# A change to a kernel

A Trainium2 kernel in raw Bass. Each change is traced through the code before it is run; then its result is given, and at the end why.

## The inputs

The reference program's inputs, by name, type and shape:

~~~text
L0_attn_a_h: float32 [8, 512, 128]
L0_attn_a_Wqvk: float32 [128, 384]
L0_attn_a_Wo: float32 [128, 128]
L0_attn_b_Wq: float32 [128, 128]
L0_attn_b_bq: float32 [128]
L0_attn_b_Wdown: float32 [128, 32]
L0_attn_b_bdown: float32 [32]
L0_attn_b_Wup: float32 [32, 256]
L0_attn_b_bup: float32 [256]
L0_attn_b_Wout: float32 [128, 128]
L0_attn_b_bout: float32 [128]
L0_ffn_gate_w: float32 [128, 24]
L0_ffn_gate_b: float32 [24]
L0_ffn_w1: float32 [24, 128, 512]
L0_ffn_b1: float32 [24, 512]
L0_ffn_w2: float32 [24, 512, 128]
L0_ffn_b2: float32 [24, 128]
~~~

## The kernel

This version passes the check below. Parts that the changes do not touch are left out, as marked.

~~~python
import math
from contextlib import ExitStack
import concourse.bass as bass
from concourse import mybir
F32 = mybir.dt.float32
BF16 = mybir.dt.bfloat16
I32 = mybir.dt.int32
ALU = mybir.AluOpType
ACT = mybir.ActivationFunctionType
AX = mybir.AxisListType
P = 128
D = 128
BATCH, SEQ = 8, 512
TILES = BATCH * SEQ // P
TPB = SEQ // P
H, HD = 16, 8
QUADS = H // 4
UNITS = BATCH * QUADS
STEPS = 10
# ... lines 20 to 23 left out
QS_RING, KT_RING, V_RING = 4, 4, 12
RING = 2 * TPB
# ... lines 26 to 28 left out
HEADW = 64
# ... lines 30 to 32 left out
NE, FF = 24, 512
FC = FF // P
GT = 4
TOKENS = TILES * P
REGION = TOKENS + P
DUMMY = NE * REGION
ROW_W = D + 2
# ... lines 40 to 49 stand in the diff
    with ctx:
        def sb(name, shape, dt=F32):
            return ctx.enter_context(nc.sbuf_tensor(name, shape, dt))
        def ps(name, shape, dt=F32):
# ... lines 54 to 60 stand in the diff
        IDF = sb("IDF", [P, P])
        IDB = sb("IDB", [P, P], BF16)
# ... lines 63 to 77 left out
        KT = sb("KT", [P, KT_RING, 2, TPB, P], BF16)
# ... lines 79 to 82 left out
        PT = sb("PT", [P, PT_SLOTS, SEQ])
# ... lines 84 to 100 left out
        MEAN = sb("MEAN", [P, RING, 2])
# ... lines 102 to 109 left out
        IOTA_J = sb("IOTA_J", [ROW_TILES, 1])
        DEST = sb("DEST", [P, TILES, 2], I32)
        FIRST = sb("FIRST", [P, GT, NE])
        RANKS = sb("RANKS", [P, GT, NE])
        MSK = sb("MSK", [P, GT, NE], BF16)
        TOP = sb("TOP", [P, 2, GT])
# ... lines 116 to 130 stand in the diff
        B1 = sb("B1", [P, NE * FC])
        W2 = sb("W2", [P, NE, FC * D])
        B2R = sb("B2R", [P, NE * D])
        YB = sb("YB", [P, 2, D])
        XI = sb("XI", [P, STEP, ROW_W])
        XI_I, XG_I = (x.bitcast(I32) for x in (XI[:, :, :], XG[:, :, :, :, :]))
        XIT = sb("XIT", [D, 2, P])
        weights = PT[:, :, :].rearrange("p s t -> p (s t)")
        in_keys = weights[:, 0:STEP * FF]
        W1 = in_keys.rearrange("p (a n) -> p a n", a=STEP)
        HT = QT[:, :, :, :, :].rearrange("p a g s t -> p (a g s t)").bitcast(F32).rearrange("p (a c t) -> p a c t", a=2, c=FC)
# ... lines 142 to 148 stand in the diff
        f_refill = sem("f_refill")
        f_stat = sem("f_stat")
        f_var = sem("f_var")
# ... lines 152 to 160 left out
        f_eps = sem("f_eps")
# ... lines 162 to 166 left out
        r_xadd = sem("r_xadd")
# ... lines 168 to 170 left out
        r_link = sem("r_link")
# ... lines 172 to 179 left out
        e_link = sem("e_link")
        e_flat = sem("e_flat")
# ... lines 182 to 187 left out
        f_load = [sem(f"f_load{i}") for i in range(STEP)]
        f_xiT = sem("f_xiT")
        f_xit = sem("f_xit")
        f_up = sem("f_up")
        f_gelu = sem("f_gelu")
# ... lines 193 to 206 stand in the diff
        BD_B = sb("BD_B", [LATENT, 1])
        BU_W = sb("BU_W", [LATENT + 1, 2 * D])
# ... lines 209 to 211 left out
        QKR = in_keys[:, 0:16 * D].rearrange("p (a b h d) -> p a b h d", a=RING, b=2, h=H)
        VB = spent_qk[:, 0:8 * D].rearrange("p (a h d) -> p a h d", a=RING, h=H)
        PROD = weights[:, 8 * FF:16 * FF].rearrange("p (a h g d) -> p a h g d", a=2, h=H, g=H)
# ... lines 215 to 223 left out
        b_const = sem("b_const")
# ... lines 225 to 249 left out
        psG = banks[7]
# ... lines 251 to 254 left out
        LG, CAND = choice(0, GT, NE), choice(9 * NE, GT, NE)
# ... lines 256 to 258 left out
        psP, psF, psS = banks[0:2], banks[2], banks[4:6]
# ... lines 260 to 285 left out
        scoresB_done = sem("scoresB_done")
# ... lines 287 to 302 left out
        def wait(eng, semaphore, n):
            if not isinstance(n, int) or n > 0:
                eng.wait_ge(semaphore, n)
# ... lines 306 to 316 left out
        def over_steps(slot):
            for n in range((TPB - AHEAD) * STEPS, (UNITS + 9) * STEPS):
                slot(n, n // STEPS, n % STEPS)
        def unit(u):
            return 0 <= u < UNITS
        def ready(u):
            return min(max(u, 0), UNITS)
        def batches_added(u):
            return min(max((u - 2) // 4, 0), BATCH)
        def routes(n):
            return [(g, n - 40 * g - 60) for g in range(GROUPS) if 0 <= n - 40 * g - 60 < 80]
# ... lines 328 to 347 stand in the diff
            for e in range(0, NE, 6):
                sp.dma_start(places[e:e + 6, c * chunk:(c + 1) * chunk, :].rearrange("e (p a) w -> p e (a w)", p=P),
                             XI[:, :, :].rearrange("p a w -> p (a w)").unsqueeze(1).broadcast_to([P, 6, STEP * ROW_W])
                             ).then_inc(f_empty[c], 16)
            if c == GROUPS // 2 - 1:
                sp.dma_start(places[:, TOKENS:REGION, :].rearrange("e p w -> p e w")[:, 0:NE],
                             XI[:, 0:1, :].broadcast_to([P, NE, ROW_W])).then_inc(f_empty[c], 16)
                if ph == 0:
                    sp.dma_start(rows_in[DUMMY:DUMMY + P, :], XI[:, 0, :]).then_inc(f_empty[c], 16)
        def emptied(eng, ph, c):
            last = c == GROUPS // 2 - 1
            eng.wait_ge(f_empty[c], 16 * ((4 + last) * (ph + 1) + last))
# ... lines 360 to 366 stand in the diff
            for i in range(times):
                pe.matmul(bank[:, :], ZB[:, 0:P], ZB[:, :], start=True, stop=True)
        def tiles_at(x, T, count=1):
# ... lines 370 to 372 left out
        def group_stats(dve, n, T0, par, i):
            if i == 0:
                wait(dve, f_var, n)
            if i < 2:
                for t in range(2 * i, 2 * i + 2):
                    a = dve.bn_stats(STAT[:, t, :], row_at(X, T0 + t))
                if i == 1:
                    a.then_inc(f_stat, 1)
            if i == 2:
                dve.wait_ge(f_stat, n + 1)
            if i >= 2:
                a = dve.bn_aggr(MEAN[:, par * GT + i - 2, :], STAT[:, i - 2, :])
            if i == 5:
                a.then_inc(f_var, 1)
        def deviation(pool, n, stats, rsd, shift, var_done, power_done, done):
            pool.wait_ge(var_done, n + 1)
            pool.tensor_scalar(rsd, stats[:, :, 1], EPS, None, ALU.add).then_inc(power_done, 1)
            pool.tensor_scalar(shift, stats[:, :, 0], -1.0, None, ALU.mult).then_inc(power_done, 1)
# ... lines 391 to 393 left out
            pool.tensor_tensor(shift, shift, rsd, ALU.mult).then_inc(done, 1)
# ... lines 395 to 397 left out
        def add_eps(dve, n, stats, var_done, done):
            dve.wait_ge(var_done, n + 1)
            dve.tensor_scalar(stats[:, :, 0], stats[:, :, 0], -1.0, None, ALU.mult)
            dve.tensor_scalar(stats[:, :, 1], stats[:, :, 1], EPS, None, ALU.add).then_inc(done, 1)
        def power(pool, n, stats, rsd, shift, eps_done, power_done, done):
# ... lines 403 to 405 left out
            pool.tensor_tensor(shift, stats[:, :, 0], rsd, ALU.mult).then_inc(done, 1)
        def group_power(pool, n, par):
            group = slice(par * GT, (par + 1) * GT)
            power(pool, n, MEAN[:, group, :], RSD[:, group], SHIFT[:, group], f_eps, bf_pow, f_rstd)
        def route_power(pool, n):
            wait(pool, r_xg, n)
            wait(pool, r_xadd, n)
# ... lines 413 to 448 left out
        def route_copy(act, n):
            act.wait_ge(r_xT, n + 1)
            act.activation(XGT[:, :, :], psG[:, :].rearrange("p (t c) -> p t c", t=GT), ACT.Copy).then_inc(r_xTc, 1)
# ... lines 452 to 459 left out
        def linker(dve, done, base):
            count = [0]
            def link(ins):
                count[0] += 1
                ins.then_inc(done, 1)
                dve.wait_ge(done, base + count[0])
            return link
        def over_e(x):
            return x.unsqueeze(2).broadcast_to([P, GT, NE])
        def over_t(x):
            return x.unsqueeze(1).broadcast_to([P, GT, NE])
        def route_top(dve, n, i):
            k = 0 if i < 7 else 1
            wait(dve, r_link, R_LINKS * n + i)
# ... lines 474 to 490 left out
            a.then_inc(r_link, 1)
            if i == 8:
                dve.tensor_tensor(TDIF[:, :], TOP2, TOP[:, 0, :], ALU.subtract).then_inc(r_top, 1)
            if i == 11:
                dve.wait_ge(r_link, R_LINKS * n + 12)
                dve.tensor_tensor(MSK[:, :, :], O1H[0][:, :, :], O1H[1][:, :, :], ALU.add).then_inc(r_mask, 1)
# ... lines 497 to 499 left out
        def route_ranks(pe, n):
            pe.wait_ge(r_mask, n + 1)
            ranks = psG[:, GT * NE:(2 * GT + 1) * NE].rearrange("p (t e) -> p t e", e=NE)
            pe.matmul(ranks[:, 0:GT], UT[:, :], MSK[:, :, :], start=True, stop=False, skip_group_check=True)
            for b in range(GT):
                mm = pe.matmul(ranks[:, b + 1:GT + 1], ONESB[:, :], MSK[:, b:b + 1, :].broadcast_to([P, GT - b, NE]),
                               start=False, stop=(b == GT - 1), skip_group_check=True)
# ... lines 507 to 521 stand in the diff
                dve.wait_ge(r_g1, n + 1)
                dve.reciprocal(XG[:, par, :, 0, D], EXP1[:, :]).then_inc(r_g2, 1)
            if i == 2:
                for k in range(2):
                    c = dve.tensor_reduce(POSF[:, :, k], O1H[k][:, :, :], AX.X, ALU.add)
                c.then_inc(r_link, 1)
                dve.wait_ge(r_g2, n + 1)
                dve.tensor_tensor(XG[:, par, :, 1, D], EXPD[:, :], XG[:, par, :, 0, D], ALU.mult).then_inc(r_gate, 1)
            if i == 3:
                dve.tensor_copy(POS[:, par, :, :], POSF[:, :, :]).then_inc(r_pos, 1)
        def keep_more(dve, n):
            wait(dve, r_xadd, n)
            dve.wait_ge(r_rstd, n + 1)
            dve.tensor_scalar(RSG1[:, :], RSG[:, :], 1.0, None, ALU.add).then_inc(r_more, 1)
        def keep_scaled(act, n, T0):
# ... lines 537 to 539 left out
            a.then_inc(r_xadd, 1)
        def route_keep(eng, n, par, T0):
            eng.tensor_tensor(tiles_at(X, T0, GT), tiles_at(X, T0, GT), XG[:, par, :, 0, 0:D], ALU.add).then_inc(r_xadd, 1)
# ... lines 543 to 547 left out
        def route_send(pool, n, par, rows):
            if rows[0] == (0, 0):
                emptied(pool, n // GROUPS, n % GROUPS // 2)
            for t, k in rows:
# ... lines 552 to 576 stand in the diff
            def read(j0):
                eng.load(regs, table[0:1, j0:j0 + count])
                return [eng.snap(r, min_val=0, max_val=most) for r in regs]
            return read
        def read_ahead(eng, name, *tables):
            readers = [[numbers(eng, f"{name}{h}_{i}_", table, most) for i, (table, most) in enumerate(tables)]
                       for h in range(2)]
            def read(c):
                if c < ROW_TILES // STEP:
                    now[c % 2] = [r(STEP * c) for r in readers[c % 2]]
            return read
        def tile_number(j, i=0):
            return now[j // STEP % 2][i][j % STEP]
        def over_rows(body, read=None, back=READ_AT):
            if read:
                read(0)
            for j in range(ROW_TILES):
                if read and j % STEP == back:
                    read(j // STEP + 1)
                body(j, j % STEP)
        def per_buffer(ph, j, dmas):
            return 16 * dmas * (ph * (ROW_TILES // STEP) + j // STEP + 1)
        def sent_before(eng, ph, j, back):
# ... lines 600 to 611 stand in the diff
            def load_weights(j, u):
                e = tile_number(j, 0)
                sp.dma_start(W1[:, u, :], w1[bass.ds(e, 1), :, :].rearrange("a p n -> (a p) n")).then_inc(f_load[u], 16)
            def load_rows(j, u):
                r = tile_number(j, 1)
                sp.dma_start(XI[:, u, :], rows_in[bass.ds(r, P), :]).then_inc(f_load[u], 16)
            def load(j, u):
                sent_before(sp, ph, j, STEP)
                if j == STEP_FIRST:
                    for i in range(STEP_FIRST):
                        load_weights(i, i)
                    emptied(sp, ph, GROUPS // 2 - 1)
                    for par in range(2):
                        sp.wait_ge(r_scat[par], 16 * GT * GROUPS * (ph + 1))
                    for i in range(STEP_FIRST):
                        load_rows(i, i)
# ... lines 628 to 651 stand in the diff
                pool.wait_ge(f_y, base + j + 1)
                wait(pool, e_settled, base + j)
                pool.tensor_tensor(SETTLE[:, 0:1], ONE[:, :], ONE[:, :], ALU.mult).then_inc(e_settled, 1)
# ... lines 655 to 660 stand in the diff
                    pool.wait_ge(f_ys[i], 16 * (ROW_TILES // STEP))
                pool.memset(XI[:, :, :], 0.0).then_inc(f_refill, 1)
                pool.wait_ge(f_refill, 1)
                pool.iota(XI_I[:, :, D + 1], pattern=[[0, STEP]], base=NOWHERE, channel_multiplier=0).then_inc(f_refill, 1)
        def experts_act(act, ph):
            base = ph * ROW_TILES
            act.activation(WARM[:, :], ONE[:, :], ACT.Gelu)
            act.wait_ge(e_tables, ph + 1)
            act.wait_ge(w2_in, 16 * (NE // W2_EXPERTS + 1))
            def gelu(j, u):
                e = tile_number(j)
                act.wait_ge(f_up, base + j + 1)
# ... lines 673 to 675 left out
                a.then_inc(f_gelu, 1)
            over_rows(gelu, read_ahead(act, f"act_expert{ph}", (EJ, NE - 1)))
# ... lines 678 to 685 stand in the diff
                pe.wait_ge(f_load[u], per_buffer(ph, j, 2))
                pe.transpose(psXI[u % 2][:, 0:P], XI[:, u, 0:D], IDF[:, :]).then_inc(f_xiT, 1)
            def up(j, u):
                pe.wait_ge(f_xit, base + j + 1)
# ... lines 690 to 693 left out
            def down(j, u):
                e = tile_number(j)
                if j + 1 >= ROW_TILES:
                    pe.wait_ge(f_y, base + j - 1)
                pe.wait_ge(f_gelu, base + j + 1)
# ... lines 699 to 703 left out
            def body(j, u):
                if j + 1 < ROW_TILES:
                    up(j + 1, (u + 1) % STEP)
                if j + 2 < ROW_TILES:
                    turn(j + 2, (u + 2) % STEP)
                down(j, u)
            pe.wait_ge(e_flat, ph + 1)
            for i in range(2):
                mm = pe.matmul(psG[0:1, i * P:i * P + ROW_TILES], ERF[:, i:i + 1], IDF[0:ROW_TILES, 0:ROW_TILES],
# ... lines 713 to 715 left out
            pe.wait_ge(w2_in, 16 * (NE // W2_EXPERTS + 1))
            turn(0, 0)
# ... lines 718 to 730 stand in the diff
        def experts_dve(dve, ph):
            base = ph * ROW_TILES
            def xi_copy(j, u):
                dve.wait_ge(f_xiT, base + j + 1)
                dve.tensor_copy(XIT[:, u % 2, :], psXI[u % 2][:, 0:P]).then_inc(f_xit, 1)
            def gated(j, u):
                e = tile_number(j)
                dve.wait_ge(f_down, base + j + 1)
                dve.tensor_tensor(YB[:, u % 2, :], psY[u % 2][:, 0:D], B2R[:, bass.ds(e * D, D)], ALU.add).then_inc(f_biased, 1)
                sent_before(dve, ph, j, 4)
                dve.wait_ge(f_biased, base + j + 1)
                dve.tensor_scalar(Y[:, u % 4, :], YB[:, u % 2, :], XI[:, u, D:D + 1], None, ALU.mult).then_inc(f_y, 1)
            def body(j, u):
# ... lines 744 to 755 stand in the diff
        def attb_load(sp):
            for dst, src in ((BQ_W[:, :], Wq), (BQ_B[:, :], bq), (BD_W[:, :], Wdown), (BD_B[:, :], bdown),
                             (BU_W[0:LATENT, :], Wup), (BU_W[LATENT:LATENT + 1, :], bup), (BO_W[:, :], Wout),
                             (BO_B[:, :], bout)):
                sp.dma_start(dst, src).then_inc(b_w_in, 16)
        def attb_pool(pool):
            def products(T, s):
# ... lines 763 to 766 left out
                for a in range(0, H, heads):
                    pool.tensor_tensor(PROD[:, par, a:a + heads], q[:, a:a + heads].unsqueeze(2).broadcast_to([P, heads, H, HD]),
                                       k.unsqueeze(1).broadcast_to([P, heads, H, HD]), ALU.mult).then_inc(b_prod, 1)
# ... lines 770 to 783 stand in the diff
                    rows = [(t, k) for t in range(GT) for k in range(2)]
                    route_send(pool, GROUPS + g - 3, (g - 3) % 2, rows)
# ... lines 786 to 792 stand in the diff
                pe.wait_ge(b_xs, T + 1)
                wait(pe, b_v, T - 1)
                pe.transpose(psP[s % 2][:, 0:P], XS[:, s % 2, :], IDF[:, :]).then_inc(b_xsT, 1)
                if T < 4:
                    spin(pe, psF, SPIN_EXPS if T == 3 else SPIN_TURNED)
# ... lines 798 to 808 left out
            def turn_out(T, s):
                pe.wait_ge(b_wv, T + 1)
                wait(pe, b_x, T)
                pe.transpose(psF[:, 0:P], BWV[:, s % 2, :], IDF[:, :]).then_inc(b_wvT, 1)
            def project_out(T, s):
                pe.wait_ge(b_wvt, T + 1)
                pe.matmul(psF[:, 0:D], BWVT[:, s % 2, :], BO_W[:, :], start=True, stop=False)
                pe.matmul(psF[:, 0:D], ONER[:, :], BO_B[:, :], start=False, stop=True).then_inc(b_o, 1)
# ... lines 817 to 822 stand in the diff
                if half == 1:
                    mm.then_inc(b_sum, 1)
            def slot(T, s, g):
                if s % GT == 0 and routed(g - 3):
                    route_ranks(pe, GROUPS + g - 3)
                if exists(T - 1):
                    total(T - 1, (s - 1) % RING, 0)
# ... lines 830 to 846 left out
        def attb_act(act):
# ... lines 848 to 853 left out
            def copies(T, s):
# ... lines 855 to 858 left out
                act.activation(QKR[:, s, 0], ps_[:, 0:D].rearrange("p (h c) -> p h c", h=H), ACT.Copy, scale=float(HD) ** -0.5).then_inc(b_qk, 1)
# ... lines 860 to 874 left out
            def slot(T, s, g):
# ... lines 876 to 885 left out
                if exists(T - 2):
                    act.wait_ge(b_wvT, T - 1)
                    act.activation(BWVT[:, s % 2, :], psF[:, 0:P], ACT.Copy).then_inc(b_wvt, 1)
# ... lines 889 to 902 left out
        def attb_dve(dve):
            def tile_at(x, T):
                return x[:, bass.ds(T, 1), :].rearrange("p a d -> p (a d)")
            def slot(T, s, g):
                V = (s - 1) % RING
                if exists(T):
                    dve.wait_ge(b_prod, 4 * (T + 1))
                    wait(dve, b_ex, T - 1)
                    dve.tensor_reduce(ATT[:, s % 2], PROD[:, s % 2], AX.X, ALU.add).then_inc(b_att, 1)
                if exists(T):
                    dve.wait_ge(b_att, T + 1)
                    dve.tensor_reduce(AMX[:, s % 2, :], ATT[:, s % 2], AX.X, ALU.max, negate=True).then_inc(b_max, 1)
                if exists(T - 3):
                    dve.wait_ge(b_o, T - 2)
                    dve.tensor_tensor(tile_at(X, T - 3), tile_at(X, T - 3), psF[:, 0:D], ALU.add).then_inc(b_x, 1)
                if exists(T - 1):
                    dve.wait_ge(b_ex, T)
                    dve.tensor_reduce(ASUM[:, :], EX[V % 2], AX.X, ALU.add).then_inc(b_red2, 1)
                    wait(dve, b_sum, T - 2)
                    dve.tensor_tensor(PROD2[V % 2],
                                      EX[V % 2].rearrange("p h g -> p g h").unsqueeze(3).broadcast_to([P, H, H, HD]),
                                      VB[:, V].unsqueeze(2).broadcast_to([P, H, H, HD]), ALU.mult).then_inc(b_p2, 1)
# ... lines 925 to 927 left out
                if exists(T - 2):
# ... lines 929 to 931 left out
                    dve.tensor_tensor(BWV[:, s % 2, :].rearrange("p (h d) -> p h d", h=H),
                                      psS[s % 2][:, 0:D].rearrange("p (h d) -> p h d", h=H),
                                      ARS[:, s % 2, :].unsqueeze(2).broadcast_to([P, H, HD]), ALU.mult).then_inc(b_wv, 1)
# ... lines 935 to 943 stand in the diff
                        group_stats(dve, GROUPS + g + 2, GT * (g + 2), g % 2, i)
                    add_eps(dve, GROUPS + g + 2, MEAN[:, g % 2 * GT:g % 2 * GT + GT, :], f_var, f_eps)
# ... lines 946 to 951 left out
                if s % GT == 2 and routed(g - 1):
# ... lines 953 to 955 left out
                    add_eps(dve, GROUPS + g - 1, MEG, r_var, r_eps)
                if s % GT == 0 and routed(g - 2):
                    keep_more(dve, GROUPS + g - 2)
# ... lines 959 to 969 stand in the diff
        def _(sp):
            def load_batch(b):
                sp.dma_start(X[:, b * TPB:(b + 1) * TPB, :], h_v[:, b * TPB:(b + 1) * TPB, :]).then_inc(x_in[b], 16)
            load_batch(0)
            sp.dma_start(WQ[:, :], Wqvk).then_inc(w_in, 16)
            sp.dma_start(WO[:, :], Wo).then_inc(w_in, 16)
            for b in range(1, BATCH):
                load_batch(b)
            ffn_consts_sp(sp)
# ... lines 979 to 981 left out
            sp.dma_start(B1[:, :], b1).then_inc(w2_in, 16)
            attb_load(sp)
            sp.dma_start(B2R[:, :], b2.broadcast_to([P, NE * D])).then_inc(b2_in, 16)
            experts_sp(sp, 0)
            experts_sp(sp, 1)
            sp.wait_ge(out_sent, 16 * GROUPS)
        def split_parts(pool, u):
# ... lines 989 to 998 left out
            pool.tensor_tensor(qs[:, :, 0:3, :], spread(q, 3), ones(3), ALU.mult).then_inc(hi_done, 1)
            pool.tensor_tensor(ks[:, :, 2:5, :], spread(k, 3), ones(3), ALU.mult).then_inc(hi_done, 1)
            pool.wait_ge(hi_done, 2 * u + 2)
            pool.tensor_tensor(rq, q, qs[:, :, 2, :], ALU.subtract).then_inc(r1_done, 1)
            pool.tensor_tensor(rk, k, ks[:, :, 2, :], ALU.subtract).then_inc(r1_done, 1)
            pool.wait_ge(r1_done, 2 * u + 2)
            pool.tensor_tensor(qs[:, :, 3:6:2, :], spread(rq, 2), ones(2), ALU.mult).then_inc(mid_done, 1)
            pool.tensor_tensor(ks[:, :, 0:6:5, :], spread(rk, 2), ones(2), ALU.mult).then_inc(mid_done, 1)
            pool.wait_ge(mid_done, 2 * u + 2)
            pool.tensor_tensor(qs[:, :, 4, :], rq, qs[:, :, 5, :], ALU.subtract).then_inc(parts_done, 1)
            pool.tensor_tensor(ks[:, :, 1, :], rk, ks[:, :, 5, :], ALU.subtract).then_inc(parts_done, 1)
        def normalize(pool, T):
# ... lines 1011 to 1014 left out
            pool.tensor_scalar(XN[:, :], row_at(X, T), MEAN[:, r, 0:1], RSD[:, r:r + 1], ALU.subtract,
                               ALU.mult).then_inc(xn_done, 1)
        @block.gpsimd
        def _(pool):
            pool.memset(NHALF[:, :], -0.5).then_inc(const_a, 1)
            pool.memset(ONE[:, :], 1.0).then_inc(const_a, 1)
# ... lines 1021 to 1027 left out
            for m in (IDF, IDB):
                pool.affine_select(out=m[:, :], in_=m[:, :], compare_op=ALU.not_equal, fill=1.0, base=0,
                                   pattern=[[-1, P]], channel_multiplier=1).then_inc(const_ready, 1)
# ... lines 1031 to 1034 left out
            def mark(x, width, op, fill, base, step, by_row):
                pool.affine_select(out=x, in_=x, compare_op=op, fill=fill, base=base, pattern=[[step, width]],
                                   channel_multiplier=by_row).then_inc(const_ready, 1)
# ... lines 1038 to 1083 left out
        def _(pe):
# ... lines 1085 to 1119 left out
            def scoresA(n, u, k):
# ... lines 1121 to 1130 left out
                for i, (j, t, at) in enumerate(parts):
                    rows = slice(HEADW * (j % 2), HEADW * (j % 2) + K48)
# ... lines 1133 to 1135 left out
            def scoresB(m, u, k):
# ... lines 1137 to 1146 left out
                for i, (j, t, at) in enumerate(parts):
                    rows = slice(HEADW * (j % 2), HEADW * (j % 2) + K48 + 2)
# ... lines 1149 to 1151 left out
            def pv(u, piece):
                T0, slot0 = u // QUADS * TPB, u % 2 * STEPS
                pe.wait_ge(exp_done, STEPS * u + (4, 4, 8, 10)[piece])
# ... lines 1155 to 1219 left out
            def first_batch():
# ... lines 1221 to 1224 left out
                pe.wait_ge(w_in, 32)
                for T in range(TPB):
# ... lines 1227 to 1233 stand in the diff
            over_steps(slot)
            pe.wait_ge(x1_done, BATCH)
# ... lines 1236 to 1243 stand in the diff
        @block.scalar
        def _(act):
# ... lines 1246 to 1271 left out
            def kT_copy(u):
                act.wait_ge(kT_done, u + 1)
                act.activation(KT[:, u % KT_RING], psT, ACT.Copy).then_inc(kT_copied, 1)
            def exps(m, u, k):
                if k == 0:
                    wait(act, pv_done, u - 1)
                act.wait_ge(scoresB_done, m + 1)
                act.activation(PT[:, m % PT_SLOTS, :], psB[m % 2][:, :], ACT.Exp, scale=float(D) ** -0.5).then_inc(exp_done, 1)
# ... lines 1280 to 1317 left out
        def _(dve):
# ... lines 1319 to 1332 left out
            def m_parts(u):
                par, qs = u % 2, QS[:, u % QS_RING]
                m = NM[:, par].rearrange("p t h -> p (t h)")
                dve.wait_ge(max_done, STEPS * (u + 1))
                dve.tensor_reduce(NM[:, par, 2, :], PX[:, par, :, 0:3], AX.X, ALU.max, negate=True)
                dve.tensor_reduce(NM[:, par, 0, :], PX[:, par, :, 3:4], AX.X, ALU.max, negate=True).then_inc(nm_done, 1)
                dve.wait_ge(nm_done, u + 1)
                dve.wait_ge(qT_done, u + 1)
                dve.tensor_reduce(qs[:, :, K48], m.unsqueeze(2), AX.X, ALU.max).then_inc(m_hi_done, 1)
# ... lines 1342 to 1345 left out
                with nc.allow_low_precision(reason="the rest of the maximum behind its first bf16 part"):
                    dve.tensor_reduce(qs[:, :, K48 + 1], NMP[:, par].rearrange("p i t h -> p (t h) i"), AX.X,
                                      ALU.add).then_inc(m_done, 1)
            def weigh(u):
# ... lines 1350 to 1357 left out
                dve.tensor_tensor(WV[:, :, 32 * q:32 * q + 32].rearrange("p t (j d) -> p t j d", j=4), o[:, :, :, 0:HD],
                                  rs.unsqueeze(3).broadcast_to([P, TPB, 4, HD]), ALU.mult).then_inc(wv_done, 1)
            def add_attention(b):
                dve.wait_ge(wo_done, b + 1)
                dve.tensor_tensor(tiles_at(X, TPB * b, TPB), tiles_at(X, TPB * b, TPB),
                                  psM[:, :].rearrange("p (t c) -> p t c", t=TPB), ALU.add).then_inc(x1_done, 1)
            def slot(n, u, k):
# ... lines 1365 to 1374 left out
                for g in range(2, GROUPS):
                    j = n - STEPS * (4 * g - 9)
                    if j in LN_J:
# ... lines 1378 to 1382 left out
                        group_stats(dve, g, GT * g, g % 2, LN_J[j])
                for g, j in routes(n):
# ... lines 1385 to 1387 left out
                        route_stats(dve, g, GT * g, STATS_J[j])
                    if j in TOP_J:
# ... lines 1390 to 1395 stand in the diff
            dve.memset(LT[LATENT:LATENT + 1, :, :], 1.0).then_inc(b_const, 1)
            dve.wait_ge(x_in[0], 16)
            for i in range(6):
                group_stats(dve, 0, 0, 0, i)
            dve.memset(QS[:, :, :, :], 0.0).then_inc(const_v, 1)
            dve.memset(KS[:, :, :, 0:K48 + 2], 1.0).then_inc(const_v, 1)
            dve.memset(KS[:, :, :, K48 + 2:HEADW], 0.0).then_inc(const_v, 1)
            dve.wait_ge(x_in[1], 16)
# ... lines 1404 to 1421 stand in the diff
    import concourse.bacc as _bacc
    from concourse import mybir as _mybir
# ... lines 1424 to 1456 left out
~~~

## The check

Each version is built for the chip and then run in the instruction-level simulator with its race detector on. The run must end, and the outputs must be finite and agree with the reference within bounds. A version can fail by a data race, a semaphore race, a deadlock, NaN or inf, wrong values, a read of memory that it has not written, or a refusal by the build. The simulator fills memory that was never written with NaN and refuses most reads of bytes that still belong to an earlier tile. The race detector takes semaphore waits and drains, with what follows from them, as order. Queue order serves between TensorE's matmuls and transposes, except in the row-tile case below; on another engine it does not order a compute instruction's write after an earlier compute instruction's read, whatever the distance. It also counts as data races, when nothing orders them, two engines on one PSUM bank and 32-partition quadrant, reads included; two matmuls from different row tiles of one tiling mode into one bank and quadrant; and two Pool instructions in which different Q7 cores both read or both write the same 16 partitions, the cores being counted from each operand's start partition. A wait on an engine's compute instruction covers its earlier compute instructions. Most reads of SBUF or PSUM bytes last written under another tensor's name are refused, padding included.

## Change 1, to the kernel above

~~~diff
--- before.py
+++ after.py
@@ -40,10 +40,20 @@
 STEP = 8
 READ_AT = 4
 STEP_FIRST = 4
-SPIN_FETCH, SPIN_TURNED, SPIN_QUERIES, SPIN_EXPS = 48, 2, 2, 18
+SPIN_TURNED, SPIN_QUERIES, SPIN_EXPS = 2, 2, 18
 ROW_TILES = STEP * -(-((2 * TOKENS - NE) // P + NE) // STEP)
+GROUPS = TILES // GT
+CELLS = GROUPS * NE
+HEAD = CELLS - NE - 1
+def last_tile_of(g):
+    return (2 * (g + 1) * GT * P + NE * (P - 1)) // P - 1
+def fetch_at(g):
+    return last_tile_of(g) + STEP
+def combine_at(g):
+    return last_tile_of(g) + 6
+def send_at(g):
+    return fetch_at(g) + 7
 W2_EXPERTS = 6
-SEND_LAG = 3
 NOWHERE = 2 * 2 * TOKENS
 def hybrid_layer(nc, h, Wqvk, Wo, gate_w, gate_b, w1, w2pack, b1, b2, Wq, bq, Wdown, bdown, Wup, bup, Wout, bout, out):
     ctx = ExitStack()
@@ -54,7 +64,6 @@
             return ctx.enter_context(nc.psum_tensor(name, shape, dt))
         def sem(name):
             return ctx.enter_context(nc.semaphore(name))
-        GROUPS = TILES // GT
         X = sb("X", [P, TILES, D])
         NHALF = sb("NHALF", [P, GT])
         ONE = sb("ONE", [P, 1])
@@ -116,15 +125,18 @@
         TDIF = sb("TDIF", [P, GT])
         EXPD = sb("EXPD", [P, GT])
         EXP1 = sb("EXP1", [P, GT])
-        RUN0 = sb("RUN0", [P, NE])
-        RUN = sb("RUN", [P, NE])
+        RUNS = sb("RUNS", [P, GROUPS + 1, NE])
         POS = sb("POS", [P, 2, GT, 2], I32)
-        CE = sb("CE", [ROW_TILES, NE])
-        TI = sb("TI", [ROW_TILES, NE], I32)
-        TF = sb("TF", [ROW_TILES, NE])
-        TEND = sb("TEND", [ROW_TILES, NE])
-        ONES_E = sb("ONES_E", [ROW_TILES, NE])
-        CMP = sb("CMP", [ROW_TILES, NE])
+        spent_kt = KT[0:ROW_TILES, :, :, :, :].rearrange("p r g t c -> p (r g t c)").bitcast(F32)
+        def scratch(at, n):
+            return spent_kt[:, at:at + n]
+        TK = scratch(0, CELLS + NE)
+        TI = spent_kt.bitcast(I32)[:, CELLS + NE:2 * (CELLS + NE)]
+        TN, TEND = scratch(2 * (CELLS + NE), CELLS), scratch(3 * CELLS + 2 * NE, CELLS)
+        TV, TDV = scratch(4 * CELLS + 2 * NE, CELLS + 1), scratch(5 * CELLS + 3 * NE, CELLS)
+        TSUM = scratch(6 * CELLS + 3 * NE, 2 * CELLS)
+        DE = sb("DE", [P, CELLS])
+        ERB = sb("ERB", [ROW_TILES, 2])
         ERF = sb("ERF", [ROW_TILES, 2])
         EJ = sb("EJ", [1, ROW_TILES], I32)
         RJ = sb("RJ", [1, ROW_TILES], I32)
@@ -142,7 +154,10 @@
         WARM = sb("WARM", [P, 1])
         SETTLE = sb("SETTLE", [P, 1])
         Y = sb("Y", [P, 4, D])
-        YC = in_keys.rearrange("p (a k t d) -> p a k t d", a=4, k=2, t=GT)
+        ahead_of_last = weights[:, 8 * FF:16 * FF].rearrange("p (a k t d) -> p a k t d", a=4, k=2, t=GT)
+        of_last = weights[:, 4 * FF:6 * FF].rearrange("p (k t d) -> p k t d", k=2, t=GT)
+        def arrived(g):
+            return of_last if g == GROUPS - 1 else ahead_of_last[:, g % 4]
         f_w_in = sem("f_w_in")
         f_const = sem("f_const")
         f_empty = [sem(f"f_empty{i}") for i in range(GROUPS // 2)]
@@ -193,14 +208,14 @@
         f_down = sem("f_down")
         f_y = sem("f_y")
         f_ys = [sem(f"f_ys{i}") for i in range(STEP)]
-        f_yc = [[sem(f"f_yc{ph}{i}") for i in range(2 + 2 * ph)] for ph in range(2)]
+        f_yc = [sem(f"f_yc{g}") for g in range(GROUPS)]
         f_ysum = sem("f_ysum")
         f_done = sem("f_done")
         rows_in = nc.dram_tensor("rows_in", [(NE + 1) * REGION, ROW_W], F32, kind="Internal").ap()
         rows_out = nc.dram_tensor("rows_out", [2 * TOKENS, D], F32, kind="Internal").ap()
         rows_out_v = rows_out.rearrange("(k t p) d -> p k t d", p=P, k=2)
         R_LINKS = 15
-        E_LINKS = 10
+        E_HEAD, E_LINKS = 15, 26
         BQ_W = sb("BQ_W", [D, D])
         BQ_B = sb("BQ_B", [1, D])
         BD_W = sb("BD_W", [D, LATENT])
@@ -328,20 +343,22 @@
         def ffn_consts_pool(pool):
             pool.memset(UT[:, :], 1.0).then_inc(f_const, 1)
             pool.memset(ONESB[:, :], 1.0).then_inc(f_const, 1)
-            pool.memset(ONES_E[:, :], 1.0).then_inc(f_const, 1)
+            pool.memset(DE[:, :], 1.0).then_inc(f_const, 1)
             pool.memset(ONER[:, :], 1.0).then_inc(f_const, 1)
             pool.memset(XI[:, :, :], 0.0).then_inc(f_const, 1)
             pool.iota(IOTA_E[:, :], pattern=[[1, NE]], base=0, channel_multiplier=0,
                       allow_small_or_imprecise_dtypes=True).then_inc(f_const, 1)
             pool.iota(IOTA_J[:, :], pattern=[[0, 1]], base=0, channel_multiplier=1,
                       allow_small_or_imprecise_dtypes=True).then_inc(f_const, 1)
-            pool.iota(RUN0[:, :], pattern=[[REGION, NE]], base=0, channel_multiplier=0,
+            pool.iota(RUNS[:, 0, :], pattern=[[REGION, NE]], base=0, channel_multiplier=0,
                       allow_small_or_imprecise_dtypes=True).then_inc(f_const, 1)
             pool.iota(DEST[:, :, :], pattern=[[P, TILES], [TOKENS, 2]], base=0, channel_multiplier=1).then_inc(f_const, 1)
             pool.wait_ge(f_const, 9)
             pool.affine_select(out=UT[:, :], in_=UT[:, :], compare_op=ALU.is_gt, fill=0.0, base=0,
                                pattern=[[1, P]], channel_multiplier=-1).then_inc(f_const, 1)
             pool.iota(XI_I[:, :, D + 1], pattern=[[0, STEP]], base=NOWHERE, channel_multiplier=0).then_inc(f_const, 1)
+            pool.memset(DE[:, NE - 1:CELLS - 1:NE], float(1 - NE)).then_inc(f_const, 1)
+            pool.memset(DE[:, CELLS - 1:CELLS], 0.0).then_inc(f_const, 1)
         def empty_rows(sp, ph, c):
             places = rows_in.rearrange("(e r) w -> e r w", r=REGION)
             chunk = P * STEP
@@ -360,7 +377,7 @@
         def ffn_consts_sp(sp):
             sp.dma_start(GW[:, :], gate_w).then_inc(f_w_in, 16)
             sp.dma_start(GB[:, :], gate_b.broadcast_to([P, NE])).then_inc(f_w_in, 16)
-            sp.wait_ge(f_const, 11)
+            sp.wait_ge(f_const, 13)
             for c in range(GROUPS // 2):
                 empty_rows(sp, 0, c)
         def spin(pe, bank, times):
@@ -507,15 +524,16 @@
             mm.then_inc(r_rank, 1)
         def route_rows(dve, n, par, i):
             wait(dve, r_link, R_LINKS * n + 12 + min(i, 3))
+            before, after = (RUNS[:, n % GROUPS + more, :] for more in range(2))
             if i == 0:
                 dve.wait_ge(r_rank, n + 1)
                 ranks = psG[:, GT * NE:2 * GT * NE].rearrange("p (t e) -> p t e", e=NE)
-                dve.tensor_tensor(CAND[:, :, :], ranks, over_t(RUN[:, :]), ALU.add)
-                dve.tensor_tensor(RANKS[:, :, :], ranks, over_t(RUN[:, :]), ALU.add).then_inc(r_link, 1)
+                dve.tensor_tensor(CAND[:, :, :], ranks, over_t(before), ALU.add)
+                dve.tensor_tensor(RANKS[:, :, :], ranks, over_t(before), ALU.add).then_inc(r_link, 1)
                 dve.wait_ge(r_exp, n + 1)
                 dve.tensor_scalar(EXP1[:, :], EXPD[:, :], 1.0, None, ALU.add).then_inc(r_g1, 1)
             if i == 1:
-                dve.tensor_tensor(RUN[:, :], RUN[:, :], psG[:, 2 * GT * NE:(2 * GT + 1) * NE], ALU.add)
+                dve.tensor_tensor(after, before, psG[:, 2 * GT * NE:(2 * GT + 1) * NE], ALU.add)
                 dve.tensor_tensor(O1H[0][:, :, :], O1H[0][:, :, :], CAND, ALU.mult)
                 c = dve.tensor_tensor(O1H[1], O1H[1], RANKS[:, :, :], ALU.mult)
                 c.then_inc(r_link, 1)
@@ -552,25 +570,57 @@
                 pool.indirect_dma_start(out=rows_in, in_=XG[:, par, t, k, :], in_offset=None,
                                         out_offset=bass.IndirectOffsetOnAxis(ap=POS[:, par, t, k:k + 1], axis=0),
                                         ).then_inc(r_scat[par], 16)
+        def tile_counts(dve, link, q0, q1):
+            rows = slice(0, ROW_TILES)
+            counts = TK.rearrange("p (q e) -> p q e", e=NE)[:, q0:q1]
+            whole = TI[:, q0 * NE:q1 * NE]
+            link(dve.tensor_tensor(counts, RUNS[rows, q0:q1, :],
+                                   RUNS[rows, 0:1, :].broadcast_to([ROW_TILES, q1 - q0, NE]), ALU.subtract))
+            link(dve.tensor_scalar(whole, TK[:, q0 * NE:q1 * NE], float(P - 1), None, ALU.add))
+            link(dve.tensor_scalar(whole, whole, 7, None, ALU.arith_shift_right))
+            link(dve.tensor_copy(TK[:, q0 * NE:q1 * NE], whole))
+        def cell_places(dve, link, c0, c1):
+            n = (c1 - c0) // NE
+            link(dve.tensor_tensor(TV[:, c0:c1], TK[:, c0 + NE:c1 + NE], TEND[:, c0:c1], ALU.subtract))
+            link(dve.scalar_tensor_tensor(TV[:, c0:c1].rearrange("p (q e) -> p q e", e=NE),
+                                          TV[:, c0:c1].rearrange("p (q e) -> p q e", e=NE), float(P),
+                                          RUNS[0:ROW_TILES, 0:1, :].broadcast_to([ROW_TILES, n, NE]), ALU.mult, ALU.add))
+        def passed_cells(dve, link, c0, c1, total):
+            steps = TSUM[:, 0:2 * (c1 - c0)].rearrange("p (a c) -> p a c", a=2)
+            link(dve.tensor_tensor(TDV[:, c0:c1], TV[:, c0 + 1:c1 + 1], TV[:, c0:c1], ALU.subtract))
+            dve.scalar_tensor_tensor(steps[:, 0], TEND[:, c0:c1], IOTA_J[:, :], DE[0:ROW_TILES, c0:c1], ALU.is_le, ALU.mult)
+            link(dve.scalar_tensor_tensor(steps[:, 1], TEND[:, c0:c1], IOTA_J[:, :], TDV[:, c0:c1], ALU.is_le, ALU.mult))
+            link(dve.tensor_reduce(total, steps, AX.X, ALU.add))
+        def ones_over(n):
+            return ONE[0:ROW_TILES, :].broadcast_to([ROW_TILES, n])
+        def head_tables(dve, ph):
+            link = linker(dve, e_link, E_LINKS * ph)
+            dve.wait_ge(r_link, R_LINKS * (GROUPS * (ph + 1) - 1))
+            tile_counts(dve, link, 0, GROUPS)
+            cells = CELLS - NE
+            link(dve.tensor_tensor(TN[:, 0:cells], TK[:, NE:NE + cells], TK[:, 0:cells], ALU.subtract))
+            link(dve.tensor_tensor_scan(TEND[:, 0:cells], ones_over(cells), TN[:, 0:cells], 0.0, ALU.mult, ALU.add))
+            link(dve.tensor_copy(TN[:, cells - 1:cells], TEND[:, cells - 1:cells]))
+            link(dve.memset(TV[:, CELLS:CELLS + 1], float(DUMMY)))
+            cell_places(dve, link, 0, cells)
+            passed_cells(dve, link, 0, HEAD, ERB[:, :])
+            link(dve.tensor_tensor(ERB[:, 1:2], ERB[:, 1:2], TV[:, 0:1], ALU.add))
+            link(dve.scalar_tensor_tensor(ERB[:, 1:2], IOTA_J[:, :], float(P), ERB[:, 1:2], ALU.mult, ALU.add))
         def expert_tables(dve, ph):
-            link = linker(dve, e_link, E_LINKS * ph)
+            link = linker(dve, e_link, E_LINKS * ph + E_HEAD)
+            dve.wait_ge(e_link, E_LINKS * ph + E_HEAD)
             dve.wait_ge(r_link, R_LINKS * GROUPS * (ph + 1))
-            rows = slice(0, ROW_TILES)
-            link(dve.tensor_tensor(CE[:, :], RUN[rows, :], RUN0[rows, :], ALU.subtract))
-            link(dve.tensor_scalar(TI[:, :], CE[:, :], float(P - 1), None, ALU.add))
-            link(dve.tensor_scalar(TI[:, :], TI[:, :], 7, None, ALU.arith_shift_right))
-            link(dve.tensor_copy(TF[:, :], TI[:, :]))
-            link(dve.tensor_tensor_scan(TEND[:, :], ONES_E[:, :], TF[:, :], 0.0, ALU.mult, ALU.add))
-            link(dve.tensor_scalar(CMP[:, :], TEND[:, :], IOTA_J[:, :], None, ALU.is_le))
-            dve.tensor_scalar(TF[:, :], TF[:, :], -float(P), float(REGION), ALU.mult, ALU.add)
-            link(dve.tensor_reduce(ERF[:, 0:1], CMP[:, :], AX.X, ALU.add))
-            link(dve.tensor_tensor(CMP[:, :], CMP[:, :], TF[:, :], ALU.mult))
-            link(dve.tensor_reduce(ERF[:, 1:2], CMP[:, :], AX.X, ALU.add))
-            dve.scalar_tensor_tensor(ERF[:, 1:2], IOTA_J[:, :], float(P), ERF[:, 1:2], ALU.mult, ALU.add).then_inc(e_flat, 1)
+            tile_counts(dve, link, GROUPS, GROUPS + 1)
+            cells = CELLS - NE
+            link(dve.tensor_tensor(TN[:, cells:CELLS], TK[:, CELLS:CELLS + NE], TK[:, cells:CELLS], ALU.subtract))
+            link(dve.tensor_tensor_scan(TEND[:, cells - 1:CELLS], ones_over(NE + 1), TN[:, cells - 1:CELLS], 0.0,
+                                        ALU.mult, ALU.add))
+            cell_places(dve, link, cells, CELLS)
+            passed_cells(dve, link, HEAD, CELLS, ERF[:, :])
+            dve.tensor_tensor(ERF[:, :], ERF[:, :], ERB[:, :], ALU.add).then_inc(e_flat, 1)
             dve.wait_ge(e_turned, ph + 1)
             dve.tensor_scalar(EJ[:, :], psG[0:1, 0:ROW_TILES], float(NE - 1), None, ALU.min)
             dve.tensor_scalar(RJ[:, :], psG[0:1, P:P + ROW_TILES], float(DUMMY), None, ALU.min).then_inc(e_tables, 1)
-            link(dve.tensor_copy(RUN[:, :], RUN0[:, :]))
         now = {}
         def numbers(eng, name, table, most, count=STEP):
             regs = [eng.alloc_register(f"{name}{u}") for u in range(count)]
@@ -600,12 +650,10 @@
             if j >= back or ph == 1:
                 eng.wait_ge(f_ys[(j - back) % STEP], per_buffer(ph, j - back, 1))
         def fetch(eng, ph, g, k):
-            buffers = len(f_yc[ph])
-            before = ph * GROUPS + max(g + 1 - buffers, 0)
-            if before > 0:
-                eng.wait_ge(f_done, before)
-            eng.dma_start(YC[:, 4 - buffers + g % buffers, k, :, :],
-                          rows_out_v[:, k, g * GT:(g + 1) * GT, :]).then_inc(f_yc[ph][g % buffers], 16)
+            if 4 <= g < GROUPS - 1:
+                eng.wait_ge(f_done, ph * GROUPS + g - 3)
+            eng.dma_start(arrived(g)[:, k, :, :],
+                          rows_out_v[:, k, g * GT:(g + 1) * GT, :]).then_inc(f_yc[g], 16)
         def experts_sp(sp, ph):
             base = ph * ROW_TILES
             sp.wait_ge(e_tables, ph + 1)
@@ -628,24 +676,30 @@
                 if j >= STEP_FIRST:
                     load_rows(j, u)
                     load_weights(j, u)
-            over_rows(load, read_ahead(sp, f"sp_number{ph}", (EJ, NE - 1), (RJ, DUMMY)))
             def send_group(g):
                 sp.wait_ge(f_done, GROUPS + g + 1)
                 sp.dma_start(out_v[:, g * GT:(g + 1) * GT, :], X[:, g * GT:(g + 1) * GT, :]).then_inc(out_sent, 16)
+            def body(j, u):
+                load(j, u)
+                for g in range(GROUPS - 1):
+                    if j == fetch_at(g):
+                        fetch(sp, ph, g, 0)
+                        fetch(sp, ph, g, 1)
+                    if ph == 1 and j == send_at(g):
+                        send_group(g)
+            over_rows(body, read_ahead(sp, f"sp_number{ph}", (EJ, NE - 1), (RJ, DUMMY)))
             for i in range(STEP):
                 sp.wait_ge(f_ys[i], 16 * (ROW_TILES // STEP) * (ph + 1))
-            for g in range(GROUPS):
-                fetch(sp, ph, g, 0)
-                if ph == 0:
-                    fetch(sp, ph, g, 1)
-                    if 3 <= g <= GROUPS // 2 + 2:
-                        sp.wait_ge(f_refill, 2)
-                        empty_rows(sp, 1, g - 3)
-                if ph == 1 and g >= SEND_LAG:
-                    send_group(g - SEND_LAG)
+            fetch(sp, ph, GROUPS - 1, 0)
+            if ph == 0:
+                fetch(sp, ph, GROUPS - 1, 1)
+                sp.wait_ge(f_refill, 2)
+                for c in range(GROUPS // 2):
+                    empty_rows(sp, 1, c)
             if ph == 1:
-                for g in range(GROUPS - SEND_LAG, GROUPS):
-                    send_group(g)
+                for g in range(GROUPS):
+                    if send_at(g) >= ROW_TILES:
+                        send_group(g)
         def experts_pool(pool, ph):
             base = ph * ROW_TILES
             def body(j, u):
@@ -655,6 +709,9 @@
                 pool.indirect_dma_start(out=rows_out, out_offset=bass.IndirectOffsetOnAxis(ap=XI_I[:, u, D + 1:D + 2], axis=0),
                                         in_=Y[:, u % 4, :], in_offset=None, bounds_check=2 * TOKENS - 1,
                                         oob_is_err=False).then_inc(f_ys[u], 16)
+                for g in range(2):
+                    if ph == 0 and j == combine_at(g) + 6:
+                        group_power(pool, GROUPS + g, g)
             over_rows(body)
             if ph == 0:
                 for i in range(STEP):
@@ -678,8 +735,7 @@
             if ph == 1:
                 for i in range(STEP):
                     act.wait_ge(f_ys[i], 16 * (ROW_TILES // STEP) * (ph + 1))
-                for g in range(GROUPS):
-                    fetch(act, ph, g, 1)
+                fetch(act, ph, GROUPS - 1, 1)
         def experts_pe(pe, ph):
             base = ph * ROW_TILES
             def turn(j, u):
@@ -718,13 +774,12 @@
             turn(1, 1)
             up(0, 0)
             over_rows(body, read_ahead(pe, f"pe_expert{ph}", (EJ, NE - 1)))
-        def combine(eng, ph, g, par):
+        def combine(eng, ph, g):
             n = ph * GROUPS + g
             x = tiles_at(X, GT * g, GT)
-            buffers = len(f_yc[ph])
-            y = YC[:, 4 - buffers + par]
+            y = arrived(g)
             wait(eng, f_done, n)
-            eng.wait_ge(f_yc[ph][par], (g - par) * (32 // buffers) + 32)
+            eng.wait_ge(f_yc[g], 32 * (ph + 1))
             eng.tensor_tensor(y[:, 0], y[:, 0], y[:, 1], ALU.add).then_inc(f_ysum, 1)
             eng.wait_ge(f_ysum, n + 1)
             eng.tensor_tensor(x, x, y[:, 0], ALU.add).then_inc(f_done, 1)
@@ -744,12 +799,22 @@
                 if j + 2 < ROW_TILES:
                     xi_copy(j + 2, (u + 2) % STEP)
                 gated(j, u)
+                for g in range(GROUPS - 1):
+                    if j == combine_at(g):
+                        if g == 0:
+                            dve.wait_ge(r_xadd, GROUPS * (ph + 1))
+                        combine(dve, ph, g)
+                    if ph == 0 and g < 2 and j == combine_at(g) + 2:
+                        dve.wait_ge(f_done, g + 1)
+                        for i in range(6):
+                            group_stats(dve, GROUPS + g, GT * g, g, i)
+                        add_eps(dve, GROUPS + g, MEAN[:, g * GT:(g + 1) * GT, :], f_var, f_eps)
             dve.wait_ge(b2_in, 16)
             dve.wait_ge(e_tables, ph + 1)
             xi_copy(0, 0)
             xi_copy(1, 1)
             over_rows(body, read_ahead(dve, f"dve_expert{ph}", (EJ, NE - 1)))
-            dve.wait_ge(r_xadd, GROUPS * (ph + 1))
+            combine(dve, ph, GROUPS - 1)
         def over_eights(slot):
             for T in range(-3, TILES + 3 * GT):
                 slot(T, T % RING, T // GT)
@@ -770,14 +835,12 @@
             def slot(T, s, g):
                 if exists(T + 1):
                     products(T + 1, (s + 1) % RING)
-                if s % GT == 0 and 1 <= g + 1 < GROUPS:
+                if s % GT == 0 and 2 <= g + 1 < GROUPS:
                     group_power(pool, GROUPS + g + 1, (g + 1) % 2)
                 if s % GT == 3 and routed(g - 1):
                     route_power(pool, GROUPS + g - 1)
                 if s % GT == 0 and routed(g - 2):
                     route_numbers(pool, GROUPS + g - 2, g % 2, GT * (g - 2))
-                if s % GT == 0 and 2 <= g + 2 < GROUPS:
-                    combine(pool, 0, g + 2, g % 2)
                 if s % GT == 1 and routed(g - 3):
                     route_settle(pool, GROUPS + g - 3)
                 if s % GT == 1 and routed(g - 3) and g >= GROUPS:
@@ -786,7 +849,7 @@
                 if s % GT > 0 and routed(g - 3) and g < GROUPS:
                     rows = (((0, 0), (0, 1), (1, 0)), ((1, 1), (2, 0), (2, 1)), ((3, 0), (3, 1)))[s % GT - 1]
                     route_send(pool, GROUPS + g - 3, (g - 3) % 2, rows)
-            group_power(pool, GROUPS, 0)
+            pool.wait_ge(f_done, GROUPS - 1)
             over_eights(slot)
         def attb_pe(pe):
             def turn_in(T, s):
@@ -817,6 +880,8 @@
             def total(T, s, half):
                 if half == 0:
                     pe.wait_ge(b_p2, T + 1)
+                    if T == 0:
+                        pe.wait_ge(f_y, ROW_TILES)
                     wait(pe, b_wv, T - 1)
                 for v in range(half * H // 2, (half + 1) * H // 2):
                     mm = pe.matmul(psS[s % 2][:, 0:D], IDF[:, :], PROD2[s % 2][:, v, :, :], start=(v == 0), stop=(v == H - 1))
@@ -935,9 +1000,7 @@
                 if s % GT == 0 and routed(g - 3):
                     for i in range(4):
                         route_rows(dve, GROUPS + g - 3, (g - 3) % 2, i)
-                if s % GT == 1 and 1 <= g + 2 < GROUPS:
-                    if g + 2 == 1:
-                        combine(dve, 0, 1, 1)
+                if s % GT == 1 and 2 <= g + 2 < GROUPS:
                     dve.wait_ge(f_done, g + 3)
                     dve.wait_ge(b_xs, max(GT * (g + 1), 0))
                     for i in range(6):
@@ -959,11 +1022,8 @@
                 if s % GT == 3 and routed(g - 2):
                     for i in range(6, 12):
                         route_top(dve, GROUPS + g - 2, i)
-            combine(dve, 0, 0, 0)
-            dve.wait_ge(f_done, 1)
-            for i in range(6):
-                group_stats(dve, GROUPS, 0, 0, i)
-            add_eps(dve, GROUPS, MEAN[:, 0:GT, :], f_var, f_eps)
+                if T == 4 * GROUPS + 5:
+                    head_tables(dve, 1)
             over_eights(slot)
             dve.wait_ge(b_x, TILES)
         @block.sync
@@ -1227,7 +1287,7 @@
                     pe.wait_ge(xT_copied, T + 1)
                     pe.matmul(banks[T][:, 0:3 * D], WVT[:, T, :], WQ[:, :], start=True, stop=True).then_inc(qkv_done, 1)
             first_batch()
-            pe.wait_ge(f_const, 11)
+            pe.wait_ge(f_const, 13)
             pe.wait_ge(f_w_in, 32)
             pe.wait_ge(const_ready, 26)
             pe.wait_ge(const_v, 5)
@@ -1236,8 +1296,6 @@
             experts_pe(pe, 0)
             pe.wait_ge(b_w_in, 16 * 8)
             pe.wait_ge(zeros_in, 1)
-            pe.wait_ge(f_y, ROW_TILES)
-            spin(pe, psF, SPIN_FETCH)
             attb_pe(pe)
             pe.wait_ge(b_x, TILES)
             experts_pe(pe, 1)
@@ -1390,6 +1448,9 @@
                         route_top(dve, g, TOP_J[j])
                     if j in ROWS_J:
                         route_rows(dve, g, g % 2, ROWS_J[j])
+                    if g == GROUPS - 2 and j == 43:
+                        dve.wait_ge(scoresB_done, STEPS * UNITS)
+                        head_tables(dve, 0)
             dve.memset(ZB[:, :], 0.0).then_inc(zeros_in, 1)
             dve.memset(psO[:, :], 0.0).then_inc(const_v, 1)
             dve.memset(V[:, :, :, HD], 1.0).then_inc(const_v, 1)
@@ -1404,18 +1465,14 @@
             for i in range(6):
                 group_stats(dve, 1, GT, 1, i)
             dve.wait_ge(f_w_in, 32)
-            dve.wait_ge(f_const, 11)
-            dve.tensor_copy(RUN[:, :], RUN0[:, :]).then_inc(b_const, 1)
-            dve.wait_ge(b_const, 2)
+            dve.wait_ge(f_const, 13)
+            dve.wait_ge(b_const, 1)
             over_steps(slot)
             expert_tables(dve, 0)
             experts_dve(dve, 0)
-            dve.wait_ge(e_link, E_LINKS)
             attb_dve(dve)
             expert_tables(dve, 1)
             experts_dve(dve, 1)
-            for g in range(GROUPS):
-                combine(dve, 1, g, g % len(f_yc[1]))
 _OUTS = [((BATCH, SEQ, D), 'float32')]
 def kernel(**inputs):
     import numpy as _np
~~~

### Trace

1. Hunks in order.
- Constants: GROUPS, CELLS=192, HEAD=167, and fetch/combine/send schedules by row tile.
- RUN and RUN0 become RUNS; table scratch moves into KT; DE and ERB are new.
- YC becomes `ahead_of_last` (PT slots 8-15) and `of_last` (PT slots 4-5). There is one f_yc semaphore per group.
- E_HEAD=15, E_LINKS=26; f_const goes from 11 to 13; RUNS indices enter route_rows.
- Tile tables are split into head_tables and expert_tables.
- SP fetches and sends inside its row loop; Pool runs group_power for groups 0 and 1 there; ACT fetches only group 7.
- DVE combines groups 0-6 in its row loop and group 7 after it.
- attb: combines are removed, Pool gets a wait on f_done 7, and `total` waits for f_y.
- PE drops its f_y wait and spin. head_tables calls are added at j==43 and T==37.

2. Numbers. ROW_TILES is 8*ceil(87/8)=88. last_tile_of(g) is (1024(g+1)+3048)//128-1 = 8g+30. So fetch is 8g+38, combine 8g+36 and send 8g+45. For g=6 they are 86, 84 and 93. Fetches for g 0..6 all fall below 88. Sends for g 0..5 fall in the loop (last 85), and 6 and 7 follow in the tail, giving all eight out_sent.

3. Does the bound hold? After groups 0..g, the tiles number sum_e ceil(count/128), at most (1024(g+1)+24*127)/128, so the last index is 8g+30. This requires row tiles to be ordered by (group, expert) cell, which steps 4 and 5 test.

4. Table values. TK[q,e] is ceil((RUNS[q]-RUNS[0])/128). TN[c]=TK[c+24]-TK[c], and its scan gives the inclusive end TEND[c]. Tile j in cell c has expert tile index j+TK[c+24]-TEND[c], so its row is 128j+TV[c], as cell_places computes. passed_cells telescopes over TEND[c] <= j. DE is 1, is -23 at c=23,47,...,167 (slice 23:191:24, seven entries), and is 0 at 191. ERB adds TV[0] and 128j once. With every cell passed, the row is DUMMY+128j, clipped to DUMMY, and the expert is 23. The values agree with the old meaning.

5. Split at 167. The head writes TK 0..191, TEND 0..167 and TV 0..167, and sums c=0..166, whose TDV reads up to TV[167]. It stores TEND[167] in TN[167]. The tail scans 167..191 from initial 0, so its first output is TEND[167] again. The tail writes TV 168..191, and TV[192]=DUMMY comes from the head memset. Every read element has a writer.

6. Scratch overlap? KT holds 4*2*4*128 bf16 = 2048 fp32. TK is 0-216, TI 216-432, TN 432-624, TEND 624-816, TV 816-1009, TDV 1032-1224, TSUM 1224-1608. These are disjoint and inside KT, and all under KT's own name.

7. Link counts. Head: 4+1+1+1+1+2+3+1+1=15. Tail: 4+1+1+2+3=11, total 26. Both constants agree. The unlinked `steps[:, 0]` write precedes a linked instruction, and that wait covers earlier ones. The final ERF add is covered in the next phase through e_flat and e_turned.

8. Is KT free at head_tables(0)? It waits scoresB_done 320, so all PE reads and the ACT copies before them are ordered. Can that wait hang? Group 6 with j=43 is n=343. By n=340 DVE's weigh(31) has already waited for oT_done 32, which needs every score. r_link 105 needs group 6's three route_rows; ROWS_J is not printed, and the call stands after the ROWS_J test. In phase 1, T=36 runs route_rows for n=14 and T=37 waits 15*15=225, which is reached. No cycle is visible.

9. RUNS: group n reads RUNS[n%8] and writes RUNS[n%8+1], each after r_link waits; RUNS[8] exists. Row 0 is never overwritten, so the dropped reset is not needed. Phase 1 overwrites come after linked table reads. f_const: nine, then UT, XI, DE, DE give 13. The DE fixups follow wait 9, so they follow the first memset. b_const loses one increment and the printed wait drops to 1; any other waiter is not printed.

10. Fetch in the row loop. SP load(38) waits f_ys of tile 30, and earlier loads waited tiles 0..29, so group 0's rows_out rows have landed. Later scatters in flight write other tokens' rows, since by step 3 group 0's rows all lie in tiles up to 30; padding rows carry NOWHERE and are dropped by bounds_check. Do overlapping ranges count as a race? The addresses written are disjoint. This is the delicate access.

11. Deadlock between DVE and SP? DVE after gated(36) waits for a fetch that SP issues at 38, which needs scatter 30, hence f_y 31: already done. Middle trip g=4: DVE at 68 waits for SP at 70. Load 70 needs tile 62, and fetch 4 needs f_done 1, made at DVE 36. Last: DVE 84 waits for SP 86, which needs tile 78; send_group(5) at SP 85 needs f_done 14 from DVE 76. All are reachable. Each f_yc[g] gets 32 per phase, matching 32*(ph+1).

12. Landing buffers. Slots 8-15 were PT, then PROD. SP fetches in phase 0 only after all r_scat, hence after every pv; in phase 1 after e_tables 2, hence after DVE consumed PROD. Fetch 4 waits for combine 0, 5 for 1, 6 for 2. Pool writes PROD only after f_done 7. Group 7's of_last covers fp32 2048..3071 of PT; QKR ends at 2048. W1 slots 4-5 are free after all f_ys, which SP and phase 1's ACT wait for. Phase 1 W1 loads follow e_tables 2, after combine 7. These close.

13. X and statistics. Combine 0 waits r_xadd 8*(ph+1), then each combine waits f_done n. Stats for groups 0 and 1 run at DVE 38 and 46 after f_done 1 and 2, with f_var 8 and 9 already reached. Pool's group_power at 42 and 50 waits f_eps 1 and 2, made at DVE 38 and 46. attb resumes at group 2, with b_xs 4 waited before MEAN half 0 is overwritten. No group is skipped or repeated.

14. PE enters attb without f_y 88. turn_in may write banks 0-1 and spin bank 2 while DVE still reads psY for tiles 86 and 87. psXI was released by f_xit before `up`, and the up banks by f_gelu before `down`. Only psY is open. Its banks are not printed. `total` into banks 4-5 waits b_p2, which DVE issues after gated(87), plus f_y 88. A collision needs psY in banks 0-3, which no printed line shows.

15. Operands: `ones_over` is a step-0 SBUF read, all table inputs start at partition 0, and scalar_tensor_tensor takes IOTA_J as a [88,1] scalar; these are legal on VectorE. SBUF grows about 0.9 KB net and semaphores by two; neither total can be formed.

16. Refill: SP fetches group 7, waits f_refill 2, then empties all four chunks in phase 0. Pool makes f_refill before its f_done wait, so no cycle. Counts in `emptied` are unchanged.

17. Weighing: counts, table arithmetic and buffer lifetimes close. The riskiest new access is the fetch of rows_out beside running scatters, closed by `sent_before(sp, ph, j, STEP)` with last_tile_of. Residual doubt lies in the psY banks and ROWS_J. The forecast is that the version passes.

Verdict before the run: it passes the check (chance of passing: 79 in 100).

### Result

The version passed the check. It also gave the right result on a Trainium2 chip.

## Why change 1 passed

A near version deadlocked:

~~~text
DeadlockException: Deadlock detected!
simulate(): machine quiescent with 30 timeline(s) still parked — deadlock:
  core 0 I-1484: parked on SemWait { wait: SyncWait { sync_type: semaphore, id: 145, ant_name: Some("e_tables"), wait_mode: sem_ge_imm, wait_value: Some(2), wait_reg: None }, receive_overhead_ns: 0 }
  core 0 I-15481: parked on SemWait { wait: SyncWait { sync_type: semaphore, id: 129, ant_name: Some("r_mask"), wait_mode: sem_ge_imm, wait_value: Some(16), wait_reg: None }, receive_overhead_ns: 29 }
[cut]
~~~

From that version to this one:

~~~diff
--- before.py
+++ after.py
@@ -216,5 +216,5 @@
         rows_out_v = rows_out.rearrange("(k t p) d -> p k t d", p=P, k=2)
         R_LINKS = 15
-        E_HEAD, E_LINKS = 15, 27
+        E_HEAD, E_LINKS = 15, 26
         BQ_W = sb("BQ_W", [D, D])
         BQ_B = sb("BQ_B", [1, D])
~~~

Phase 1 takes its semaphore base from a constant: `linker(dve, e_link, E_LINKS * ph)`. That constant must equal the increments phase 0 really makes.

`head_tables` links 15 instructions: four in `tile_counts`, four single links, two in `cell_places`, three in `passed_cells` and two on ERB. `expert_tables` links 4+1+1+2+3 = 11. The sum is 26, and `E_HEAD, E_LINKS = 15, 26` agrees.

With 27, phase 0 still runs, because its bases are 0 and 15. At T=37 `head_tables(dve, 1)` has base 27. Its first link raises `e_link` from 26 to 27, and `dve.wait_ge(done, base + count[0])` asks for 28. Only later DVE instructions could supply that, so the queue blocks itself.

The message shows waiters behind it. `e_tables` needs 2, which `expert_tables(dve, 1)` makes later. `r_mask` needs 16, made by `route_top` for n=15 at T=39, just after T=37; its waiter is likely PE in `route_ranks`. The parked `e_link` wait is not among the uncut lines. The rule, that a wait on a semaphore which only its own queue raises must be reachable by increments issued before it on that queue, comes from the code.

The trace in hindsight. The forecast was right. Step 7 decided it: its head count 15, tail count 11 and total 26 match on recount, and the near version breaks exactly that sum. Steps 8 and 9 leaned partly on left-out lines, ROWS_J and other `b_const` waiters; step 14 left psY's banks unprinted. The pass shows that this run met no hang at `head_tables(dve, 0)`, no reported bank conflict after PE dropped its `f_y` wait, no refusal of the new operands or for space, and no reported race on rows_out. The correct chip run supports the values but does not by itself exclude a timing hazard.

To carry over. When a change splits or adds linked instructions whose semaphore base is a constant times the phase, count every increment of one phase, helpers included, and test the first wait of the next phase against that sum.
